# A change to a kernel

A Trainium2 kernel in raw Bass. Each change is traced through the code before it is run; then its result is given, and at the end why.

## The inputs

From the reference program:

~~~python
kernel_name = 'mk_recurrent_d1_jaxref_r8_b968c3'
_drawn_inputs = setup_inputs
def setup_inputs(seed: int=0):
    np.random.seed(seed)
    _w = jnp.asarray
    def _L0_attn_setup():
        import jax, jax.numpy as jnp
        import numpy as np
        H, P, N, DM = (32, 64, 64, 128)
        DI = H * P
        TH = H * (N // 2)
        DPROJ = 2 * DI + 2 * N + H + TH + H
        def _rms(x, w, eps=1e-05):
            return x * jax.lax.rsqrt(jnp.mean(x * x, -1, keepdims=True) + eps) * w
        key = jax.random.key(seed)
        ks = jax.random.split(key, 5)
        return {'u': jax.random.normal(ks[0], (2, 256, DM), jnp.float32), 'in_proj_w': jax.random.normal(ks[1], (DPROJ, DM), jnp.float32) * (1.0 / np.sqrt(DM)), 'dt_bias': jax.random.normal(ks[2], (H,), jnp.float32), 'A_log': jnp.log(jax.random.uniform(ks[3], (H,), jnp.float32, 1.0, 16.0)), 'D': jnp.ones((H,), jnp.float32), 'B_norm_w': jnp.ones((N,), jnp.float32), 'C_norm_w': jnp.ones((N,), jnp.float32), 'B_bias': jnp.ones((H, N), jnp.float32), 'C_bias': jnp.ones((H, N), jnp.float32), 'norm_w': jnp.ones((DI,), jnp.float32), 'out_proj_w': jax.random.normal(ks[4], (DM, DI), jnp.float32) * (1.0 / np.sqrt(DI))}
    _L0_attn_in = _L0_attn_setup()
    def _L0_ffn_setup():
        import jax, jax.numpy as jnp
        import numpy as np
        FP8_E4M3_MAX = 448.0
        def fake_quant_fp8(t):
            amax = jnp.max(jnp.abs(t))
            scale = FP8_E4M3_MAX / jnp.maximum(amax, 1e-12)
            q = (t * scale).astype(jnp.float8_e4m3fn).astype(jnp.float32)
            return q / scale
        key = jax.random.key(seed)
        k1, k2, k3 = jax.random.split(key, 3)
        d_in, d_out = (128, 128)
        x = jax.random.normal(k1, (4, 1024, d_in), dtype=jnp.float32)
        weight = jax.random.normal(k2, (d_out, d_in), dtype=jnp.float32) * (1.0 / np.sqrt(d_in))
        bias = jax.random.normal(k3, (d_out,), dtype=jnp.float32) * 0.01
        return {'x': x, 'weight': weight, 'bias': bias}
    _L0_ffn_in = _L0_ffn_setup()
    _d = {'L0_attn_u': _L0_attn_in['u'], 'L0_attn_in_proj_w': _L0_attn_in['in_proj_w'], 'L0_attn_dt_bias': _L0_attn_in['dt_bias'], 'L0_attn_A_log': _L0_attn_in['A_log'], 'L0_attn_D': _L0_attn_in['D'], 'L0_attn_B_norm_w': _L0_attn_in['B_norm_w'], 'L0_attn_C_norm_w': _L0_attn_in['C_norm_w'], 'L0_attn_B_bias': _L0_attn_in['B_bias'], 'L0_attn_C_bias': _L0_attn_in['C_bias'], 'L0_attn_norm_w': _L0_attn_in['norm_w'], 'L0_attn_out_proj_w': _L0_attn_in['out_proj_w'], 'L0_ffn_weight': _L0_ffn_in['weight'], 'L0_ffn_bias': _L0_ffn_in['bias']}
    _x0 = _d['L0_attn_u']
    _d['L0_attn_u'] = jax.random.normal(jax.random.fold_in(jax.random.key(seed), 1), (4, 1024, 128), dtype=_x0.dtype)
    del _x0
    return _d
def setup_inputs(seed=0):
    import zlib
    import numpy as np
    out = dict(_drawn_inputs(seed))
    spreads = {'L0_attn_D': (1.0, 0.6),
     'L0_attn_B_norm_w': (1.0, 0.6),
     'L0_attn_C_norm_w': (1.0, 0.6),
     'L0_attn_B_bias': (1.0, 0.6),
     'L0_attn_C_bias': (1.0, 0.6),
     'L0_attn_norm_w': (1.0, 0.2)}
    factors = {'L0_ffn_bias': 8.0}
    for name, (base, spread) in spreads.items():
        noise = np.random.default_rng([zlib.crc32(name.encode()), seed]).standard_normal(out[name].shape)
        drawn = base * np.exp(spread * noise) if base else spread * noise
        out[name] = jnp.asarray(drawn.astype(out[name].dtype))
    for name, factor in factors.items():
        out[name] = (out[name] * factor).astype(out[name].dtype)
    return out
~~~

## The kernel

This version passes the check below. Parts that the changes do not touch are left out, as marked.

~~~python
from contextlib import ExitStack
import concourse.bass as bass
from concourse import mybir
F32 = mybir.dt.float32
BF16 = mybir.dt.bfloat16
FP8 = mybir.dt.float8e4
ALU = mybir.AluOpType
ACT = mybir.ActivationFunctionType
AX = mybir.AxisListType
P = 128
H, HD, N, DM = 32, 64, 64, 128
DI = H * HD
BATCH, L = 4, 1024
TOK = BATCH * L
NC = TOK // P
CS = 4
ST = CS * P
NS = TOK // ST
NQ = H // 4
NP = H // 2
SPB = L // ST
EPS = 1e-5
# ... lines 23 to 27 left out
def bcast(ap, shape):
    return ap.to_broadcast(shape)
def prepare(nc, keep, dram, scratch):
    u, w_in, dt_bias, a_log, d_skip, b_norm, c_norm, b_bias, c_bias, norm_w, w_out, ffn_w, ffn_b = dram
    xn_d, tc_d, bc_d = scratch
    K = keep
    with ExitStack() as ctx:
        def sb(name, shape, dt=F32):
            return ctx.enter_context(nc.sbuf_tensor(name, shape, dt))
        def sem(name):
            return ctx.enter_context(nc.semaphore(name))
        ps = [ctx.enter_context(nc.psum_tensor(f"a_ps{i}", [P, 512], F32)) for i in range(7)]
        ps_bf = ctx.enter_context(nc.psum_tensor("a_psbf", [P, 4, P], BF16))
        big = sb("a_big", [P, NC * P])
        tmp = sb("a_tmp", [P, NC * P])
        xnT = sb("a_xnT", [P, TOK])
        tcT = sb("a_tcT", [P, TOK])
        ones = K["ones"]
        one_row = sb("a_one_row", [P, 1024])
        stage2 = sb("a_stage2", [P, 11 * P])
# ... lines 48 to 50 left out
        rowb = sb("a_rowb", [P, 3 * H + P + 2 * N])
# ... lines 52 to 54 left out
        mats = sb("a_mats", [P, 3, P])
        st32 = sb("a_st32", [P, 8, 2 * NC])
        cb1 = sb("a_cb1", [H, N])
# ... lines 58 to 69 stand in the diff
        w_v = sem("a_w_v")
        w_a = sem("a_w_a")
# ... lines 72 to 77 stand in the diff
        for_act = sem("a_for_act")
        a_m = sem("a_a_m")
        block = ctx.enter_context(nc.Block())
        zx_nat = tmp[:].rearrange("p (a m) -> p a m", a=NC)
        wo_nat = tcT[:, 0:DI]
        ident = K["ident"]
        @block.sync
        def _(sp):
            sp.dma_start(big[:].rearrange("p (c m) -> p c m", c=NC),
                         u.rearrange("b (c p) m -> p (b c) m", p=P)).then_inc(loaded[0], 16)
            sp.dma_start(zx_nat, w_in[0:2 * DI].rearrange("(a p) m -> p a m", p=P)).then_inc(loaded[1], 16)
            o = 2 * DI
            sp.dma_start(stage2[:, 0:P], w_in[o:o + P]).then_inc(loaded[2], 16)
            o += P
            sp.dma_start(stage2[0:H, 9 * P:10 * P], w_in[o:o + H]).then_inc(loaded[2], 16)
            sp.dma_start(stage2[:, P:9 * P].rearrange("p (a m) -> p a m", a=8),
                         w_in[o + H:o + H + 1024].rearrange("(a p) m -> p a m", p=P)).then_inc(loaded[2], 16)
            sp.dma_start(stage2[H:2 * H, 9 * P:10 * P], w_in[o + H + 1024:o + 2 * H + 1024]).then_inc(loaded[2], 16)
            sp.dma_start(stage2[:, 10 * P:11 * P], ffn_w).then_inc(loaded[2], 16)
            sp.dma_start(wo_nat, w_out).then_inc(loaded[3], 16)
            sp.dma_start(prm[0:16, :], norm_w.rearrange("(a p) -> a p", p=P)).then_inc(loaded[4], 16)
            for i, bias in enumerate((b_bias, c_bias)):
                r = 16 + 32 * i
                sp.dma_start(prm[r:r + 16, :], bias.rearrange("(q a) n -> q (a n)", a=2)).then_inc(loaded[4], 16)
                src = bias.rearrange("(q a) (f j) -> q a f j", a=2, f=2)
                dst = prm[r + 16:r + 32, :].rearrange("q (a f j) -> q a f j", a=2, f=2)
                for f in range(2):
# ... lines 105 to 110 stand in the diff
                at += n
            sp.wait_ge(v_m, 2)
            sp.dma_start(xn_d.rearrange("s p t -> p s t"), xnT[:].rearrange("p (s t) -> p s t", s=NS)).then_inc(stored, 16)
            sp.dma_start(tc_d.rearrange("s p t -> p s t"), tcT[:].rearrange("p (s t) -> p s t", s=NS)).then_inc(stored, 16)
            sp.wait_ge(v_m, 5)
            sp.dma_start(bc_d.rearrange("s p t -> p s t"), tmp[:].rearrange("p (s t) -> p s t", s=NS)).then_inc(stored, 16)
            sp.wait_ge(stored, 48)
        @block.gpsimd
        def _(pool):
            n = [0]
            def link(ins):
# ... lines 122 to 132 stand in the diff
            link(nc.gpsimd.memset(K["zeros_bf"][:], 0.0))
            link(nc.gpsimd.memset(mats[:], 0.0))
            link(nc.gpsimd.affine_select(out=mats[:, 0, :], in_=one_row[:, 0:P], compare_op=ALU.is_ge, fill=0.0, base=0,
# ... lines 136 to 149 left out
            link(nc.gpsimd.memset(K["cols"][:, 0:1], PI / 2))
            link(nc.gpsimd.memset(K["cols"][:, 1:2], MAGIC))
            link(nc.gpsimd.memset(K["goes_on"][:], 1.0))
# ... lines 153 to 159 stand in the diff
        groups.append([stage2[:, 0:P], stage2[0:2 * H, 9 * P:10 * P], stage2[:, 10 * P:11 * P], prm[0:80, :]])
        for g in range(2):
            groups.append([stage2[:, (1 + 4 * g + i) * P:(2 + 4 * g + i) * P] for i in range(4)])
        for g in range(4):
            groups.append([wo_nat[:, (4 * g + i) * P:(4 * g + i + 1) * P] for i in range(4)])
        groups.append([cbn[:, :]])
# ... lines 166 to 177 stand in the diff
                    pe.wait_ge(w_v if g % 2 == 0 else w_a, (g - 4) // 2 + 1)
                for i, src in enumerate(srcs):
# ... lines 180 to 185 stand in the diff
            pe.wait_ge(w_a, NG // 2)
            for g in range(8):
                if g >= 4:
                    pe.wait_ge(w_v if g % 2 == 0 else w_a, NG // 2 + (g - 4) // 2 + 1)
                for i in range(4):
# ... lines 191 to 203 stand in the diff
                        last = nc.tensor.matmul(ps[g % 4][:, i * P:i * P + P], xnT[:, c * P:c * P + P], wbc[:],
                                                start=True, stop=True)
                    else:
                        c = 8 * (g - 8) + i
                        last = nc.tensor.matmul(ps[g % 4][:, i * 64:i * 64 + 64], xnT[:, c * P:c * P + P], wdl[:],
# ... lines 209 to 222 stand in the diff
                last.then_inc(w_t, 1)
            pe.wait_ge(v_m, 5)
            for c in range(NC):
                last = nc.tensor.matmul(ps[c // 16][:, (c % 16) * H:(c % 16 + 1) * H], tmp[:, c * P:c * P + P], cbT[:],
                                        start=True, stop=True)
            last.then_inc(pe_m, 1)
            pe.wait_ge(v_m, 6)
# ... lines 230 to 232 left out
            last.then_inc(pe_m, 1)
            pe.wait_ge(v_m, 7)
# ... lines 235 to 238 left out
            last.then_inc(pe_m, 1)
            pe.wait_ge(v_m, 8)
            for g in range(8):
                if g >= 1:
                    pe.wait_ge(v_m, 8 + g)
                for i in range(4):
                    last = nc.tensor.transpose(ps_bf[0:3 * H, i, :], cum3[:, 4 * g + i, :], K["ident_bf"][:])
                last.then_inc(pe_m, 1)
# ... lines 247 to 257 left out
        def _(dve):
            n = [0]
            def link(ins):
                n[0] += 1
                ins.then_inc(dch, 1)
                dve.wait_ge(dch, n[0])
            def rsqrt_refined(r, v, t):
                link(nc.vector.tensor_tensor(t, r, r, ALU.mult))
                link(nc.vector.tensor_tensor(t, t, v, ALU.mult))
                link(nc.vector.tensor_scalar(t, t, -0.5, 1.5, ALU.mult, ALU.add))
                link(nc.vector.tensor_tensor(r, r, t, ALU.mult))
# ... lines 269 to 275 stand in the diff
                if g == 10:
                    nc.vector.tensor_scalar(K["w_th"][:, 512:1024], b[:], 0.15915494309189535, None, ALU.mult).then_inc(w_v, 1)
                elif g in (12, 14):
# ... lines 279 to 282 left out
                    dve.sem_inc(w_v, 1)
                else:
                    outs = weight_out(g, nc.vector.tensor_copy)
# ... lines 286 to 315 stand in the diff
                link(nc.vector.tensor_tensor_scan(tcT[:, b * L:(b + 1) * L], one_row[:], xnT[:, b * L:(b + 1) * L],
                                                  0.0, ALU.mult, ALU.add))
            dve.sem_inc(v_m, 1)
            link(nc.vector.tensor_copy(K["sel_pair"][:].rearrange("k (h d) -> k h d", d=64),
                                       bcast(K["sel"][:].unsqueeze(2), [3 * H, H, 64])))
# ... lines 321 to 348 stand in the diff
            dve.wait_ge(a_m, 2)
# ... lines 350 to 367 stand in the diff
            link(nc.vector.tensor_tensor(v3[0], dlv[:, :, 0:H], one_h(0), ALU.add))
            link(nc.vector.tensor_scalar(s[1][:], s[0][:], -1.0, None, ALU.mult))
            link(nc.vector.tensor_tensor(s[1][:], s[1][:], s[0][:], ALU.min))
            nc.vector.tensor_copy(v3[3], dlv[:, :, H:2 * H]).then_inc(for_act, 1)
            dve.wait_ge(a_m, 3)
# ... lines 373 to 401 stand in the diff
                link(nc.vector.tensor_tensor(K["dec"][:, a:b], ps[4 + i][:], s[0][:, a:b], ALU.subtract))
            dt3 = K["dtot"][:].rearrange("p (c r) -> p c r", r=NP)
            for i in range(2):
                for j in range(2):
                    q = slice(64 * j, 64 * j + 64)
                    link(nc.vector.tensor_copy(dt3[q, 16 * i:16 * i + 16, :],
                                               ps[4 + i][q, :].rearrange("p (c r j) -> p c r j", r=NP, j=2)[:, :, :, j]))
            c0 = s[0][:].rearrange("p (c h) -> p c h", h=H)
            for i in range(3):
                part = cum3[:, :, H * i:H * i + H]
                link(nc.vector.tensor_copy(part, c0))
# ... lines 413 to 419 stand in the diff
                link(nc.vector.tensor_tensor(s[3][:, a:b], s[3][:, a:b], ps[i][:], ALU.mult))
            cc3 = K["cc"][:].rearrange("p (c h) -> p c h", h=H)
# ... lines 422 to 428 stand in the diff
        def _(act):
            n = [0]
            def link(ins):
# ... lines 432 to 438 stand in the diff
                if g == 9:
                    nc.scalar.mul(K["w_th"][:, 0:512], b[:], 0.15915494309189535).then_inc(w_a, 1)
                elif g in (11, 13):
                    act.wait_ge(w_v, 5)
                    a0 = 4 * (g - 11)
                    for i in range(4):
                        link(nc.scalar.activation(K["w_o"][:, (a0 + i) * P:(a0 + i + 1) * P], b[:, i * P:i * P + P],
                                                  ACT.Copy, scale=K["prmT"][:, a0 + i:a0 + i + 1]))
# ... lines 447 to 472 stand in the diff
def units(nc, K, scratch):
    xn_d, tc_d, bc_d = scratch
    with ExitStack() as ctx:
        def sb(name, shape, dt=F32):
            return ctx.enter_context(nc.sbuf_tensor(name, shape, dt))
        def sem(name):
            return ctx.enter_context(nc.semaphore(name))
        def bank(name):
            return ctx.enter_context(nc.psum_tensor(name, [P, 512], F32))
# ... lines 482 to 489 left out
        xns = sb("xns", [P, ST])
# ... lines 491 to 510 left out
        tc_loaded, xn_loaded, bc_loaded, z_loaded = sem("tc_loaded"), sem("xn_loaded"), sem("bc_loaded"), sem("z_loaded")
        dup = [sem("dup0"), sem("dup1")]
        u_ready, bt_ready, x_ready, eb_ready = sem("u_ready"), sem("bt_ready"), sem("x_ready"), sem("eb_ready")
        st_ready, z_ready, out_ready, ssq_ready = sem("st_ready"), sem("z_ready"), sem("out_ready"), sem("ssq_ready")
        d_ready, s_ready, y_ready = sem("d_ready"), sem("s_ready"), sem("y_ready")
        e_ready, m_ready = sem("e_ready"), sem("m_ready")
        rounded, turned, absd = sem("rounded"), sem("turned"), sem("absd")
        sin_ready = sem("sin_ready")
        part_ready, rot_ready = sem("part_ready"), sem("rot_ready")
        ebs_ready, ce_ready = sem("ebs_ready"), sem("ce_ready")
        xk_ready, bw_ready = sem("xk_ready"), sem("bw_ready")
        th_ready, sz_ready, yt_ready, sq_ready = sem("th_ready"), sem("sz_ready"), sem("yt_ready"), sem("sq_ready")
# ... lines 523 to 528 stand in the diff
        T1, T2, T3, T4, T8 = NQ, 2 * NQ, 3 * NQ, 4 * NQ, 8 * NQ
        @block.sync
        def _(sp):
# ... lines 532 to 548 left out
            sp.dma_start(xns[:], xn_d[0]).then_inc(xn_loaded, 16)
# ... lines 550 to 574 left out
        def _(pe):
# ... lines 576 to 587 left out
                    last = nc.tensor.transpose(R[p][:, c * P:c * P + P], rot[:, q % 2, p, 0, c * P:c * P + P], K["ident"][:])
# ... lines 589 to 642 left out
            with pe.Fori(0, NS) as t:
                for q in range(NQ):
# ... lines 645 to 648 left out
                    pe.wait_ge(bw_ready, at(T2, t, 2 * q + 1))
                    angles(q + 2)
                    if q == 0:
                        pe.wait_ge(ssq_taken, at(1, t, 0))
                    exponents(t, q, t, 2)
                    scores(t, q, 2)
                    pe.wait_ge(bw_ready, at(T2, t, 2 * q + 2))
# ... lines 656 to 661 left out
                                                        start=True, stop=True)
                    last.then_inc(st_ready, 1)
# ... lines 664 to 669 stand in the diff
                    x_by_token((q + 1) % NQ, 0)
                    row_exponents(t, q, 1)
                    if q > 0:
                        project(t, q - 1, (0, 1))
                    pe.wait_ge(hch, at(9 * NQ, t, 9 * q + 9))
                    x_by_token((q + 1) % NQ, 1)
# ... lines 676 to 679 left out
                    for p in range(2):
                        pe.wait_ge(xk_ready, at(T2, t, 2 * q + 2 + p + 1))
                        w = K["w_zx"][:, (2 * q + p) * P:(2 * q + p + 1) * P]
                        nc.tensor.matmul(R[p][:], w, xnz[:], start=True, stop=True).then_inc(z_ready, 1)
                    for p in range(2):
                        pe.wait_ge(m_ready, at(T4, t, 4 * q + 2 * p + 2))
                        pe.wait_ge(ce_ready, at(T2, t, 2 * q + p + 1))
                        pe.wait_ge(yt_ready, at(T2, t, 2 * q - 1 + p))
                        for c in range(CS):
                            k = slice(c * P, c * P + P)
                            nc.tensor.matmul(Yp[p][:, k], xc[:, par, c, 128 * p:128 * p + 128], K["ident"][:],
                                             start=True, stop=False, is_transpose=True, skip_group_check=True)
# ... lines 692 to 701 left out
                    for p in range(2):
                        pe.wait_ge(sz_ready, at(T2, t, 2 * q + p + 1))
# ... lines 704 to 707 left out
                project(t, NQ - 1, range(CS))
                pe.wait_ge(sqa_ready, at(T2, t, T2))
                pe.wait_ge(e_ready, at(T4, t, T4 + 2))
                for c in range(CS):
                    last = nc.tensor.matmul(Dp[:, c:c + 1], sqa[:, c * P:c * P + P], K["ones"][:, 0:1],
                                            start=True, stop=True)
# ... lines 714 to 720 stand in the diff
                dve.wait_ge(sin_ready, at(T3, t, 3 * q))
                nc.vector.scalar_tensor_tensor(out=ang[:], in0=rnd[:], scalar=MAGIC, in1=R[0][:],
                                               op0=ALU.subtract, op1=ALU.subtract).then_inc(turned, 1)
            def x_scaled(t, q, tt, i):
                dve.wait_ge(x_ready, at(T2, t, 2 * q + i + 1))
                dve.wait_ge(y_ready, at(T2, t, 2 * q - 2))
                for dst, f in ((xk, "kk"), (xc, "cc")):
# ... lines 728 to 732 left out
                last.then_inc(xk_ready, 1)
            def rotation(t, q, p, w, f):
                pair = (q % NQ) * 2 + p
                col = K["prmT"][:, 16 * (1 + 2 * w + f) + pair:16 * (1 + 2 * w + f) + pair + 1]
                if w == 0 and f == 0:
                    dve.wait_ge(dup[p], t * (DUP * NQ) + DUP * (q + 1))
                    if q % NQ == 0 and p == 0:
                        dve.wait_ge(bc_loaded, (t + (q // NQ + 1)) * BC_LOADS)
# ... lines 741 to 769 left out
            with dve.Fori(0, NS) as t:
                def state(q, c):
                    dve.wait_ge(hch, at(9 * NQ, t, 9 * q + 1 + 2 * c))
                    for p in range(2):
                        dst = hs[:, c + 1, p, :] if c < CS - 1 else K["carry"][:, 2 * q + p, :]
# ... lines 775 to 777 left out
                for q in range(NQ):
# ... lines 779 to 801 left out
                    for p in range(2):
                        dve.wait_ge(th_ready, at(T2, t, 2 * q + p + 1))
                        nc.vector.scalar_tensor_tensor(out=th[:, p, :], in0=th[:, p, :], scalar=1.0, in1=R[p][:],
                                                       op0=ALU.add, op1=ALU.mult).then_inc(sz_ready, 1)
                    for p in range(2):
                        dve.wait_ge(sz_ready, at(T2, t, 2 * q + p + 1))
                        dve.wait_ge(y_ready, at(T2, t, 2 * q + p + 1))
                        dve.wait_ge(out_ready, at(T1, t, q))
# ... lines 810 to 815 stand in the diff
                nc.vector.tensor_copy(K["ssq"][:, bass.ds(t * CS, CS)], Dp[:, 0:CS]).then_inc(ssq_taken, 1)
                dve.wait_ge(out_ready, at(T1, t, T1))
                nc.vector.tensor_copy(K["s_acc"][:, bass.ds(t * ST, ST)], Op[:]).then_inc(acc_done, 1)
        @block.scalar
        def _(act):
            for s in (rounded, sin_ready, absd, e_ready, ebs_ready, th_ready, sq_ready):
                act.sem_inc(s, 1)
# ... lines 823 to 826 left out
            def sines(t, q, first=False):
                act.wait_ge(turned, at(T1, t, q + 1))
                nc.scalar.activation(rnd[:], ang[:], ACT.Abs).then_inc(absd, 1)
                if not first:
                    for p in range(2):
                        act.wait_ge(dup[p], t * (DUP * NQ) + DUP * q)
                nc.scalar.activation(tri[:, 0, :], ang[:], ACT.Sin, scale=TWO_PI).then_inc(sin_ready, 1)
                nc.scalar.activation(tri[:, 1, :], ang[:], ACT.Sin, scale=-TWO_PI).then_inc(sin_ready, 1)
                act.wait_ge(absd, at(T1, t, q + 1))
                act.wait_ge(part_ready, at(T8, t, 8 * q))
                nc.scalar.activation(tri[:, 2, :], rnd[:], ACT.Sin, scale=-TWO_PI, bias=K["cols"][:, 0:1]).then_inc(sin_ready, 1)
# ... lines 838 to 870 left out
        def _(pool):
# ... lines 872 to 887 left out
            with pool.Fori(0, NS) as t:
                pool.wait_ge(ssq_ready, at(1, t, 0))
                for q in range(NQ):
# ... lines 891 to 899 left out
                    for p in range(2):
                        pool.wait_ge(sq_ready, at(T2, t, 2 * q + p + 1))
                        pool.wait_ge(sqa_ready, at(T2, t, 2 * q + p))
                        nc.gpsimd.tensor_tensor(sqa[:], sqa[:], sq[:, p, :], ALU.add).then_inc(sqa_ready, 1)
def finish(nc, K, u, xn_d, out):
    with ExitStack() as ctx:
        def sb(name, shape, dt=F32):
            return ctx.enter_context(nc.sbuf_tensor(name, shape, dt))
        def sem(name):
            return ctx.enter_context(nc.semaphore(name))
        ps = [ctx.enter_context(nc.psum_tensor(f"f_ps{i}", [P, 512], F32)) for i in range(2)]
# ... lines 911 to 921 left out
        th = sb("f_th", [P, 2, ST])
        sr = sb("f_sr", [P, 2, ST])
# ... lines 924 to 929 stand in the diff
        scales_done = sem("f_scales")
        scaled = sem("f_scaled")
        xq_ready, g_ready, gate_done, th_done = sem("f_xq"), sem("f_g"), sem("f_gate_done"), sem("f_th_done")
        sr_done, prod_done, o_ready = sem("f_sr_done"), sem("f_prod_done"), sem("f_o_ready")
# ... lines 934 to 938 left out
        def _(sp):
# ... lines 940 to 942 left out
            for t in range(NS):
                if t >= AHEAD:
                    sp.wait_ge(o_ready, t - AHEAD + 1)
                sp.dma_start(xn[:, t % AHEAD, :], xn_d[t]).then_inc(loaded[t % AHEAD], 16)
                sp.dma_start(v4(xin[:, t % AHEAD, :]), u_v[t]).then_inc(loaded[t % AHEAD], 16)
                if t >= AHEAD - 1:
                    store(t - AHEAD + 1)
            for t in range(NS - AHEAD + 1, NS):
                store(t)
            for i in range(2):
# ... lines 953 to 958 stand in the diff
                    pe.wait_ge(gate_done, t - 1)
                for c in range(CS):
                    last = nc.tensor.matmul(ps[t % 2][:, c * P:c * P + P], xq[:, t % 2, c * P:c * P + P], wq[:], start=True, stop=True)
                last.then_inc(g_ready, 1)
        @block.scalar
        def _(act):
            act.wait_ge(for_act, 1)
            nc.scalar.activation(r[:, 1, :], r[:, 0, :], ACT.Sqrt).then_inc(root_done, 1)
            act.wait_ge(scales_done, 1)
            nc.scalar.activation(wv[:, 0, :], K["w_ffn"][:], ACT.Copy, scale=sc[:, 1:2]).then_inc(scaled, 1)
            nc.scalar.activation(wv[:, 1, :], K["w_ffn"][:], ACT.Abs, scale=sc[:, 1:2]).then_inc(scaled, 1)
            for t in range(NS + 1):
                if t < NS:
                    act.wait_ge(loaded[t % AHEAD], 32 * (t // AHEAD + 1))
                    if t >= 2:
                        act.wait_ge(xq_ready, t)
                    nc.scalar.activation(v[:, t % 2, :], xn[:, t % AHEAD, :], ACT.Copy, scale=sc[:, 0:1]).then_inc(scaled, 1)
                    nc.scalar.activation(mag[:, t % 2, :], xn[:, t % AHEAD, :], ACT.Abs, scale=sc[:, 0:1]).then_inc(scaled, 1)
                if t >= 1:
# ... lines 978 to 980 left out
                    nc.scalar.activation(th[:, (t - 1) % 2, :], gate[:, (t - 1) % 2, :], ACT.Tanh, scale=0.5).then_inc(th_done, 1)
        @block.vector
        def _(dve):
            n = [0]
            def link(ins):
                n[0] += 1
                ins.then_inc(chain, 1)
# ... lines 988 to 994 stand in the diff
            link(nc.vector.reciprocal(sc[:, 2:4], sc[:, 0:2]))
            link(nc.vector.tensor_tensor(sc[:, 4:5], sc[:, 2:3], sc[:, 3:4], ALU.mult))
            dve.wait_ge(root_done, 1)
            link(nc.vector.reciprocal(r[:, 2, :], r[:, 1, :]))
# ... lines 999 to 1003 left out
            dve.sem_inc(scales_done, 1)
            def quantise(dst, x, mg, m):
# ... lines 1006 to 1011 left out
                nc.vector.scalar_tensor_tensor(out=dst, in0=half[:, 0:m], scalar=2.0, in1=small[:, 0:m],
                                               op0=ALU.mult, op1=ALU.add).then_inc(xq_ready, 1)
# ... lines 1014 to 1041 left out
        def _(pool):
            pool.wait_ge(scales_done, 2)
            for t in range(NS + 1):
                if t < NS:
                    if t >= 2:
                        pool.wait_ge(o_ready, t - 1)
                    nc.gpsimd.tensor_tensor(v4(sr[:, t % 2, :]), v4(K["s_acc"][:, t * ST:(t + 1) * ST]),
                                            bcast(r[:, 2, t * CS:(t + 1) * CS].unsqueeze(2), [P, CS, P]), ALU.mult).then_inc(sr_done, 1)
                if t >= 1:
                    i = (t - 1) % 2
                    pool.wait_ge(prod_done, t)
                    pool.wait_ge(loaded[(t - 1) % AHEAD], 32 * ((t - 1) // AHEAD + 1))
                    if t >= 3:
                        pool.wait_ge(stored[i], 16 * ((t - 1) // 2))
                    nc.gpsimd.tensor_tensor(o[:, i, :], sr[:, i, :], xin[:, (t - 1) % AHEAD, :], ALU.add).then_inc(o_ready, 1)
def program(nc, dram, out):
    scratch = [nc.dram_tensor(n, [NS, P, ST], F32, kind="Internal").ap() for n in ("xn_t", "tc_t", "bc_t")]
# ... lines 1059 to 1065 stand in the diff
        prepare(nc, K, dram, scratch)
        units(nc, K, scratch)
        finish(nc, K, dram[0], scratch[0], out)
NAMES = ["u", "in_proj_w", "dt_bias", "A_log", "D", "B_norm_w", "C_norm_w", "B_bias", "C_bias", "norm_w", "out_proj_w"]
def kernel(**inputs):
# ... lines 1071 to 1075 left out
    for name in ["L0_attn_" + n for n in NAMES] + ["L0_ffn_weight", "L0_ffn_bias"]:
        a = np.ascontiguousarray(inputs[name])
        arrays["in_" + name] = a
        dram.append(nc.dram_tensor("in_" + name, a.shape, mybir.dt.from_np(a.dtype), kind="ExternalInput").ap())
# ... lines 1080 to 1082 left out
~~~

## The check

Each version is built for the chip and then run in the instruction-level simulator with its race detector on. The run must end, and the outputs must be finite and agree with the reference within bounds. A version can fail by a data race, a semaphore race, a deadlock, NaN or inf, wrong values, a read of memory that it has not written, or a refusal by the build. The simulator fills memory that was never written with NaN and refuses most reads of bytes that still belong to an earlier tile.

## Change 1, to the kernel above

~~~diff
--- before.py
+++ after.py
@@ -58,12 +58,12 @@
         cbs = sb("a_cbs", [H, 1])
         cbs2 = sb("a_cbs2", [H, P])
         cbb = sb("a_cbb", [P, H])
-        am = sb("a_am", [P, 2])
-        am2 = sb("a_am2", [2, 2])
+        wnc = sb("a_wnc", [P, 1])
         s = [sb(f"a_s{i}", [P, NC * H]) for i in range(4)]
         dl = sb("a_dl", [P, NC * 2 * H])
         cum3 = sb("a_cum3", [P, NC, 3 * H], BF16)
         loaded = [sem(f"a_loaded{i}") for i in range(5)]
+        ident_ready = sem("a_ident_ready")
         consts = sem("a_consts")
         xn_done = sem("a_xn_done")
         w_t = sem("a_w_t")
@@ -72,6 +72,7 @@
         stored = sem("a_stored")
         dch = sem("a_dch")
         ach = sem("a_ach")
+        centred, squared = sem("a_centred"), sem("a_squared")
         pch = sem("a_pch")
         pe_m = sem("a_pe_m")
         v_m = sem("a_v_m")
@@ -105,6 +106,8 @@
                     sp.dma_start(dst[:, :, f, :], src[:, :, 1 - f, :]).then_inc(loaded[4], 16)
             sp.dma_start(cbn[:, 0:N], c_bias).then_inc(loaded[4], 16)
             sp.dma_start(cbn[:, N:2 * N], b_bias).then_inc(loaded[4], 16)
+            for i, v in enumerate((b_norm, c_norm)):
+                sp.dma_start(wnc[N * i:N * i + N, :], v.rearrange("(n a) -> n a", a=1)).then_inc(loaded[4], 16)
             at = 0
             for v, n in ((dt_bias, H), (a_log, H), (d_skip, H), (ffn_b, P), (b_norm, N), (c_norm, N)):
                 sp.dma_start(row[0:1, at:at + n], v.rearrange("(a n) -> a n", a=1)).then_inc(loaded[4], 16)
@@ -122,11 +125,12 @@
                 n[0] += 1
                 ins.then_inc(pch, 1)
                 pool.wait_ge(pch, n[0])
-            link(nc.gpsimd.memset(ones[:], 1.0))
-            link(nc.gpsimd.memset(one_row[:], 1.0))
             link(nc.gpsimd.memset(ident[:], 0.0))
             link(nc.gpsimd.affine_select(out=ident[:], in_=ident[:], compare_op=ALU.not_equal, fill=1.0, base=0,
                                          pattern=[[-1, P]], channel_multiplier=1))
+            pool.sem_inc(ident_ready, 1)
+            link(nc.gpsimd.memset(ones[:], 1.0))
+            link(nc.gpsimd.memset(one_row[:], 1.0))
             link(nc.gpsimd.memset(K["ident_bf"][:], 0.0))
             link(nc.gpsimd.affine_select(out=K["ident_bf"][:], in_=K["ident_bf"][:], compare_op=ALU.not_equal, fill=1.0,
                                          base=0, pattern=[[-1, P]], channel_multiplier=1))
@@ -153,7 +157,7 @@
             for i in range(BATCH):
                 link(nc.gpsimd.memset(K["goes_on"][:, SPB * i:SPB * i + 1], 0.0))
             link(nc.gpsimd.memset(K["carry"][:], 0.0))
-            nc.gpsimd.memset(am2[:], 0.0).then_inc(consts, 1)
+            pool.sem_inc(consts, 1)
         groups = []
         for g in range(8):
             groups.append([zx_nat[:, 4 * g + i, :] for i in range(4)])
@@ -166,12 +170,12 @@
         NG = len(groups)
         @block.tensor
         def _(pe):
-            pe.wait_ge(consts, 1)
+            pe.wait_ge(ident_ready, 1)
             pe.wait_ge(loaded[1], 16)
             for g, srcs in enumerate(groups):
                 if g == 8:
                     pe.wait_ge(loaded[2], 80)
-                    pe.wait_ge(loaded[4], 16 * 15)
+                    pe.wait_ge(loaded[4], 16 * 17)
                 if g == 11:
                     pe.wait_ge(loaded[3], 16)
                 if g >= 4:
@@ -180,6 +184,7 @@
                     r = src.shape[0]
                     last = nc.tensor.transpose(ps[g % 4][:, i * P:i * P + r], src, ident[0:r, 0:r])
                 last.then_inc(w_t, 1)
+            pe.wait_ge(consts, 1)
             nc.tensor.matmul(ps[4][:, 0:row.shape[1]], one_row[0:1, 0:P], row[0:1, :], start=True, stop=True).then_inc(pe_m, 1)
             pe.wait_ge(xn_done, 1)
             pe.wait_ge(w_v, NG // 2)
@@ -191,13 +196,12 @@
                     c = 4 * g + i
                     last = nc.tensor.transpose(ps[g % 4][:, i * P:i * P + P], big[:, c * P:c * P + P], ident[:])
                 last.then_inc(w_t, 1)
-            pe.wait_ge(v_m, 1)
-            nc.tensor.transpose(ps[5][0:2, 0:P], am[:, 0:2], ident[:]).then_inc(pe_m, 1)
             pe.wait_ge(w_v, NG // 2 + 4)
             pe.wait_ge(w_a, NG // 2 + 4)
             for g in range(12):
                 if g >= 4:
-                    pe.wait_ge(w_v if g % 2 == 0 else w_a, NG // 2 + 4 + (g - 4) // 2 + 1)
+                    pe.wait_ge(w_v, NG // 2 + g + 1)
+                    pe.wait_ge(w_a, NG // 2 + g + 1)
                 for i in range(4 if g < 8 else 8):
                     if g < 8:
                         c = 4 * g + i
@@ -209,14 +213,13 @@
                                                 start=True, stop=True)
                 last.then_inc(w_t, 1)
             pe.wait_ge(v_m, 3)
-            nc.tensor.matmul(ps[6][:, 0:2], ones[0:2, 0:P], am2[0:2, 0:2], start=True, stop=True)
             nc.tensor.matmul(ps[6][:, 64:64 + H], cbs2[:, :], ident[0:H, 0:H], start=True, stop=True).then_inc(pe_m, 1)
             pe.wait_ge(v_m, 4)
-            pe.wait_ge(w_v, NG // 2 + 10)
-            pe.wait_ge(w_a, NG // 2 + 10)
+            pe.wait_ge(w_v, NG // 2 + 14)
+            pe.wait_ge(w_a, NG // 2 + 14)
             for g in range(8):
                 if g >= 4:
-                    pe.wait_ge(w_v if g % 2 == 0 else w_a, NG // 2 + 10 + (g - 4) // 2 + 1)
+                    pe.wait_ge(w_v if g % 2 == 0 else w_a, NG // 2 + 14 + (g - 4) // 2 + 1)
                 for i in range(4):
                     c = 4 * g + i
                     last = nc.tensor.transpose(ps[g % 4][:, i * P:i * P + P], big[:, c * P:c * P + P], ident[:])
@@ -269,7 +272,20 @@
             big3 = big[:].rearrange("p (c m) -> p c m", c=NC)
             tmp3 = tmp[:].rearrange("p (c m) -> p c m", c=NC)
             st = [st32[:, i, 0:NC] for i in range(8)]
-            dve.wait_ge(consts, 1)
+            dve.wait_ge(loaded[0], 16)
+            NB = L // P
+            for i in range(BATCH):
+                k = slice(NB * i, NB * i + NB)
+                link(nc.vector.tensor_reduce(st[0][:, k], big3[:, k], AX.X, ALU.add))
+                link(nc.vector.tensor_scalar(st[0][:, k], st[0][:, k], 1.0 / DM, None, ALU.mult))
+                nc.vector.tensor_tensor(big3[:, k], big3[:, k], bcast(st[0][:, k].unsqueeze(2), [P, NB, DM]),
+                                        ALU.subtract).then_inc(centred, 1)
+            xnT3 = xnT[:].rearrange("p (c m) -> p c m", c=NC)
+            for i in range(BATCH):
+                dve.wait_ge(squared, i + 1)
+                link(nc.vector.tensor_reduce(st[1][:, NB * i:NB * i + NB], xnT3[:, NB * i:NB * i + NB], AX.X, ALU.add))
+            link(nc.vector.tensor_scalar(st[1], st[1], 1.0 / DM, EPS, ALU.mult, ALU.add))
+            dve.sem_inc(for_act, 1)
             for g in range(0, NG, 2):
                 dve.wait_ge(w_t, g + 1)
                 b = ps[g % 4]
@@ -286,30 +302,18 @@
                     for o in outs[:-1]:
                         link(o)
                     outs[-1].then_inc(w_v, 1)
-            dve.wait_ge(w_v, NG // 2)
-            dve.wait_ge(loaded[0], 16)
-            link(nc.vector.tensor_reduce(st[0], big3, AX.X, ALU.add))
-            link(nc.vector.tensor_scalar(st[0], st[0], 1.0 / DM, None, ALU.mult))
-            dve.wait_ge(w_a, NG // 2)
-            link(nc.vector.tensor_tensor(big3, big3, bcast(st[0].unsqueeze(2), [P, NC, DM]), ALU.subtract))
-            link(nc.vector.tensor_tensor(tmp3, big3, big3, ALU.mult))
-            link(nc.vector.tensor_reduce(st[1], tmp3, AX.X, ALU.add))
-            link(nc.vector.tensor_scalar(st[1], st[1], 1.0 / DM, EPS, ALU.mult, ALU.add))
-            dve.sem_inc(for_act, 1)
             dve.wait_ge(a_m, 1)
             link(nc.vector.reciprocal(st[3], st[2]))
             rsqrt_refined(st[3], st[1], st[5])
             link(nc.vector.tensor_tensor(big3, big3, bcast(st[3].unsqueeze(2), [P, NC, DM]), ALU.mult))
             dve.sem_inc(xn_done, 1)
-            link(nc.vector.tensor_reduce(am[:, 0:1], big[:], AX.X, ALU.max))
-            link(nc.vector.tensor_reduce(st[6][:, 0:1], big[:], AX.X, ALU.min))
-            link(nc.vector.tensor_reduce(am[:, 1:2], stage2[:, 10 * P:11 * P], AX.X, ALU.max))
-            link(nc.vector.tensor_reduce(st[6][:, 1:2], stage2[:, 10 * P:11 * P], AX.X, ALU.min))
-            link(nc.vector.tensor_scalar(st[6][:, 0:2], st[6][:, 0:2], -1.0, None, ALU.mult))
-            nc.vector.tensor_tensor(am[:, 0:2], am[:, 0:2], st[6][:, 0:2], ALU.max).then_inc(v_m, 1)
+            link(nc.vector.tensor_reduce(K["mags"][:, 2 * NS:2 * NS + 1], stage2[:, 10 * P:11 * P], AX.X, ALU.max))
+            link(nc.vector.tensor_reduce(K["mags"][:, 2 * NS + 1:2 * NS + 2], stage2[:, 10 * P:11 * P], AX.X, ALU.min))
+            dve.sem_inc(v_m, 1)
             for g in range(0, 8, 2):
                 dve.wait_ge(w_t, NG + g + 1)
                 nc.vector.tensor_copy(xnT[:, 512 * g:512 * g + 512], ps[g % 4][:]).then_inc(w_v, 1)
+            dve.wait_ge(consts, 1)
             dve.wait_ge(w_a, NG // 2 + 4)
             dve.wait_ge(w_v, NG // 2 + 4)
             for b in range(BATCH):
@@ -321,28 +325,24 @@
             dve.wait_ge(pe_m, 1)
             link(nc.vector.tensor_copy(rowb[:], ps[4][:, 0:row.shape[1]]))
             link(nc.vector.tensor_copy(K["d_ffnb"][:], rowb[:, 3 * H:3 * H + P]))
-            dve.wait_ge(pe_m, 2)
-            link(nc.vector.tensor_reduce(st[6][0:2, 2:3], ps[5][0:2, 0:P], AX.X, ALU.max))
-            link(nc.vector.tensor_scalar(am2[0:2, 0:2], ident[0:2, 0:2], st[6][0:2, 2:3], None, ALU.mult))
             link(nc.vector.tensor_tensor(cb1[:], cbn[:, 0:N], cbn[:, N:2 * N], ALU.mult))
             link(nc.vector.tensor_reduce(cbs[:], cb1[:], AX.X, ALU.add))
             nc.vector.tensor_copy(cbs2[:], bcast(cbs[:], [H, P])).then_inc(v_m, 1)
             dlv = dl[:].rearrange("p (c k) -> p c k", k=64)
-            for g in range(0, 12, 2):
+            for g in range(12):
                 dve.wait_ge(w_t, NG + 8 + g + 1)
                 if g < 8:
+                    dve.wait_ge(w_a, NG // 2 + 4 + g + 1)
                     nc.vector.tensor_copy(big[:, 512 * g:512 * g + 512], ps[g % 4][:]).then_inc(w_v, 1)
-                else:
+                elif g % 2 == 0:
                     nc.vector.tensor_copy(dl[:, 512 * (g - 8):512 * (g - 7)], ps[g % 4][:]).then_inc(w_v, 1)
-            dve.wait_ge(pe_m, 3)
-            link(nc.vector.tensor_copy(K["amax"][:], ps[6][:, 0:2]))
+            dve.wait_ge(pe_m, 2)
             link(nc.vector.tensor_copy(cbb[:], ps[6][:, 64:64 + H]))
-            dve.wait_ge(w_a, NG // 2 + 10)
-            dve.wait_ge(w_v, NG // 2 + 10)
+            dve.wait_ge(w_a, NG // 2 + 14)
+            dve.wait_ge(w_v, NG // 2 + 14)
             big64 = big[:].rearrange("p (g n) -> p g n", n=N)
             tmp64 = tmp[:].rearrange("p (g n) -> p g n", n=N)
             v64, r64, t64 = st32[:, 1, :], st32[:, 3, :], st32[:, 5, :]
-            link(nc.vector.tensor_tensor(tmp[:], big[:], big[:], ALU.mult))
             link(nc.vector.tensor_reduce(v64, tmp64, AX.X, ALU.add))
             link(nc.vector.tensor_scalar(v64, v64, 1.0 / N, EPS, ALU.mult, ALU.add))
             dve.sem_inc(for_act, 1)
@@ -350,18 +350,21 @@
             link(nc.vector.reciprocal(r64, st32[:, 2, :]))
             rsqrt_refined(r64, v64, t64)
             link(nc.vector.tensor_tensor(big64, big64, bcast(r64.unsqueeze(2), [P, 2 * NC, N]), ALU.mult))
-            wn = rowb[:, 3 * H + P:3 * H + 2 * P].unsqueeze(1)
-            link(nc.vector.tensor_tensor(big3, big3, bcast(wn, [P, NC, P]), ALU.mult))
+            dve.sem_inc(v_m, 1)
+            wbw = rowb[:, 3 * H + P:3 * H + P + N]
+            link(nc.vector.tensor_tensor(wbw, wbw, rowb[:, 3 * H + P + N:3 * H + 2 * P], ALU.mult))
             pr = tcT[:, 0:NC * N].rearrange("p (c n) -> p c n", n=N)
             dve.wait_ge(stored, 32)
             link(nc.vector.tensor_tensor(pr, big3[:, :, 0:N], big3[:, :, N:2 * N], ALU.mult))
-            link(nc.vector.tensor_reduce(st[0], pr, AX.X, ALU.add))
-            dve.sem_inc(v_m, 1)
             for g in range(0, 8, 2):
                 dve.wait_ge(w_t, NG + 20 + g + 1)
-                nc.vector.tensor_copy(tmp[:, 512 * g:512 * g + 512], ps[g % 4][:]).then_inc(w_v, 1)
-            dve.wait_ge(w_a, NG // 2 + 14)
-            dve.wait_ge(w_v, NG // 2 + 14)
+                nc.vector.tensor_scalar(tmp[:, 512 * g:512 * g + 512], ps[g % 4][:], wnc[:, 0:1], None, ALU.mult).then_inc(w_v, 1)
+                if g == 2:
+                    link(nc.vector.tensor_tensor(pr, pr, bcast(wbw.unsqueeze(1), [P, NC, N]), ALU.mult))
+                if g == 6:
+                    link(nc.vector.tensor_reduce(st[0], pr, AX.X, ALU.add))
+            dve.wait_ge(w_a, NG // 2 + 18)
+            dve.wait_ge(w_v, NG // 2 + 18)
             dve.sem_inc(v_m, 1)
             v3 = [x[:].rearrange("p (c h) -> p c h", h=H) for x in s]
             one_h = lambda a: bcast(rowb[:, a * H:(a + 1) * H].unsqueeze(1), [P, NC, H])
@@ -373,29 +376,29 @@
             link(nc.vector.tensor_scalar(s[2][:], s[1][:], 1.0, None, ALU.add))
             nc.vector.tensor_copy(K["kk"][:], s[2][:]).then_inc(for_act, 1)
             link(nc.vector.tensor_scalar(K["dec"][:], s[2][:], -1.0, None, ALU.add))
+            dve.sem_inc(for_act, 1)
             link(nc.vector.tensor_tensor(s[1][:], s[1][:], K["dec"][:], ALU.subtract))
-            link(nc.vector.reciprocal(K["dec"][:], s[2][:]))
-            link(nc.vector.tensor_tensor(s[1][:], s[1][:], K["dec"][:], ALU.mult))
             link(nc.vector.tensor_scalar(s[0][:], s[0][:], 0.0, None, ALU.max))
-            link(nc.vector.tensor_tensor(s[0][:], s[0][:], s[1][:], ALU.add))
-            dve.wait_ge(a_m, 4)
-            link(nc.vector.tensor_tensor(s[0][:], s[0][:], K["kk"][:], ALU.add))
             link(nc.vector.tensor_scalar(s[3][:], s[3][:], 1.0, None, ALU.add))
             link(nc.vector.reciprocal(s[3][:], s[3][:]))
+            dve.wait_ge(a_m, 4)
+            link(nc.vector.tensor_tensor(s[1][:], s[1][:], s[2][:], ALU.mult))
+            link(nc.vector.tensor_tensor(s[0][:], s[0][:], s[1][:], ALU.add))
+            link(nc.vector.tensor_tensor(s[0][:], s[0][:], K["kk"][:], ALU.add))
             link(nc.vector.tensor_tensor(K["kk"][:], s[3][:], s[0][:], ALU.mult))
             link(nc.vector.tensor_scalar(s[1][:], s[3][:], -1.0, 1.0, ALU.mult, ALU.add))
             link(nc.vector.tensor_tensor(s[1][:], s[1][:], s[0][:], ALU.mult))
             link(nc.vector.tensor_scalar(s[0][:], s[0][:], -1.0, None, ALU.mult))
             link(nc.vector.tensor_tensor(v3[2], v3[0], one_h(1), ALU.mult))
             dve.sem_inc(v_m, 1)
-            dve.wait_ge(pe_m, 4)
+            dve.wait_ge(pe_m, 3)
             for i in range(2):
                 o = v3[3][:, 16 * i:16 * i + 16, :]
                 link(nc.vector.tensor_tensor(o, ps[i][:].rearrange("p (c h) -> p c h", h=H),
                                              bcast(st[0][:, 16 * i:16 * i + 16].unsqueeze(2), [P, 16, H]), ALU.add))
             link(nc.vector.tensor_tensor(v3[3], v3[3], bcast(cbb[:].unsqueeze(1), [P, NC, H]), ALU.add))
             dve.sem_inc(v_m, 1)
-            dve.wait_ge(pe_m, 5)
+            dve.wait_ge(pe_m, 4)
             for i in range(2):
                 a, b = 512 * i, 512 * i + 512
                 link(nc.vector.tensor_copy(s[0][:, a:b], ps[2 + i][:]))
@@ -413,7 +416,7 @@
                 if i < 2:
                     link(nc.vector.tensor_tensor(c0, c0, part, ALU.subtract))
             dve.sem_inc(v_m, 1)
-            dve.wait_ge(pe_m, 6)
+            dve.wait_ge(pe_m, 5)
             for i in range(2):
                 a, b = 512 * i, 512 * i + 512
                 link(nc.vector.tensor_tensor(K["kk"][:, a:b], K["kk"][:, a:b], ps[i][:], ALU.add))
@@ -422,7 +425,7 @@
             link(nc.vector.tensor_scalar(s[3][:], s[3][:], -1.0, None, ALU.mult))
             link(nc.vector.tensor_tensor(cc3, v3[3], one_h(2), ALU.add))
             for g in range(8):
-                dve.wait_ge(pe_m, 7 + g)
+                dve.wait_ge(pe_m, 6 + g)
                 nc.vector.tensor_copy(K["cumT"][:, 512 * g:512 * g + 512],
                                       ps_bf[0:3 * H].rearrange("p c t -> p (c t)")).then_inc(v_m, 1)
         @block.scalar
@@ -432,7 +435,9 @@
                 n[0] += 1
                 ins.then_inc(ach, 1)
                 act.wait_ge(ach, n[0])
-            act.wait_ge(consts, 1)
+            for i in range(BATCH):
+                act.wait_ge(centred, i + 1)
+                nc.scalar.activation(xnT[:, i * L:(i + 1) * L], big[:, i * L:(i + 1) * L], ACT.Square).then_inc(squared, 1)
             for g in range(1, NG, 2):
                 act.wait_ge(w_t, g + 1)
                 b = ps[g % 4]
@@ -447,26 +452,31 @@
                     act.sem_inc(w_a, 1)
                 else:
                     weight_out(g, nc.scalar.copy)[0].then_inc(w_a, 1)
-            act.wait_ge(for_act, 1)
-            nc.scalar.activation(st32[:, 2, 0:NC], st32[:, 1, 0:NC], ACT.Sqrt).then_inc(a_m, 1)
+                if g == 1:
+                    act.wait_ge(for_act, 1)
+                    nc.scalar.activation(st32[:, 2, 0:NC], st32[:, 1, 0:NC], ACT.Sqrt).then_inc(a_m, 1)
             for g in range(1, 8, 2):
                 act.wait_ge(w_t, NG + g + 1)
                 nc.scalar.copy(xnT[:, 512 * g:512 * g + 512], ps[g % 4][:]).then_inc(w_a, 1)
-            for g in range(1, 12, 2):
+            for g in range(12):
                 act.wait_ge(w_t, NG + 8 + g + 1)
-                dst = big[:, 512 * g:512 * g + 512] if g < 8 else dl[:, 512 * (g - 8):512 * (g - 7)]
-                nc.scalar.copy(dst, ps[g % 4][:]).then_inc(w_a, 1)
+                if g < 8:
+                    nc.scalar.activation(tmp[:, 512 * g:512 * g + 512], ps[g % 4][:], ACT.Square).then_inc(w_a, 1)
+                elif g % 2 == 1:
+                    nc.scalar.copy(dl[:, 512 * (g - 8):512 * (g - 7)], ps[g % 4][:]).then_inc(w_a, 1)
             act.wait_ge(for_act, 2)
             nc.scalar.activation(st32[:, 2, :], st32[:, 1, :], ACT.Sqrt).then_inc(a_m, 1)
             for g in range(1, 8, 2):
                 act.wait_ge(w_t, NG + 20 + g + 1)
-                nc.scalar.copy(tmp[:, 512 * g:512 * g + 512], ps[g % 4][:]).then_inc(w_a, 1)
+                nc.scalar.activation(tmp[:, 512 * g:512 * g + 512], ps[g % 4][:], ACT.Copy, scale=wnc[:, 0:1]).then_inc(w_a, 1)
             act.wait_ge(for_act, 3)
             link(nc.scalar.activation(rowb[:, H:2 * H], rowb[:, H:2 * H], ACT.Exp))
             link(nc.scalar.activation(s[3][:], s[3][:], ACT.Exp, scale=-1.0))
             nc.scalar.activation(s[1][:], s[1][:], ACT.Exp).then_inc(a_m, 1)
             act.wait_ge(for_act, 4)
-            nc.scalar.activation(K["kk"][:], K["kk"][:], ACT.Ln).then_inc(a_m, 1)
+            link(nc.scalar.activation(K["kk"][:], K["kk"][:], ACT.Ln))
+            act.wait_ge(for_act, 5)
+            nc.scalar.activation(s[2][:], K["kk"][:], ACT.Exp, scale=-1.0).then_inc(a_m, 1)
             act.wait_ge(v_m, 8)
             link(nc.scalar.activation(K["dec"][:], K["dec"][:], ACT.Exp))
             link(nc.scalar.activation(K["dtot"][:], K["dtot"][:], ACT.Exp))
@@ -523,6 +533,7 @@
         sqa_ready = sem("sqa_ready")
         hch = sem("hch")
         acc_done, ssq_taken = sem("acc_done"), sem("ssq_taken")
+        mags_done = sem("mags_done")
         block = ctx.enter_context(nc.Block())
         def at(per, t, k):
             return t * per + max(k, 0) + 1
@@ -664,6 +675,8 @@
                     exponents(t, q, t, 3)
                     scores(t, q, 3)
                     row_exponents(t, q, 0)
+                    if q == NQ - 2:
+                        pe.wait_ge(mags_done, at(2, t, 2))
                     if q == NQ - 1:
                         pe.wait_ge(xn_loaded, (t + 2) * 16)
                     pe.wait_ge(turned, at(T1, t, q + 3))
@@ -714,7 +727,7 @@
                 last.then_inc(ssq_ready, 1)
         @block.vector
         def _(dve):
-            for s in (turned, bw_ready, m_ready, xk_ready, hch, part_ready, sz_ready, yt_ready, acc_done, ssq_taken):
+            for s in (turned, bw_ready, m_ready, xk_ready, hch, part_ready, sz_ready, yt_ready, acc_done, ssq_taken, mags_done):
                 dve.sem_inc(s, 1)
             def angles(t, q):
                 dve.wait_ge(rounded, at(T1, t, q + 1))
@@ -810,6 +823,10 @@
                         dve.wait_ge(sq_ready, at(T2, t, 2 * q))
                         nc.vector.tensor_tensor(yT[:, p, :], Yp[p][:], th[:, p, :], ALU.mult).then_inc(yt_ready, 1)
                     b_decayed(t, q + 1, tn)
+                    if q == 2:
+                        dve.wait_ge(xn_loaded, (t + 1) * 16)
+                        for i, op in enumerate((ALU.max, ALU.min)):
+                            nc.vector.tensor_reduce(K["mags"][:, bass.ds(t * 2 + i, 1)], xns[:], AX.X, op).then_inc(mags_done, 1)
                     scores(t, q + 1, 0)
                     scores(t, q + 1, 1)
                 dve.wait_ge(ssq_ready, at(1, t, 1))
@@ -924,6 +941,9 @@
         o = sb("f_o", [P, 2, ST])
         sc = sb("f_sc", [P, 6])
         r = sb("f_r", [P, 4, NC])
+        am = sb("f_am", [P, 2])
+        am2 = sb("f_am2", [2, 3])
+        am_ready, am_out = sem("f_am_ready"), sem("f_am_out")
         loaded = [sem(f"f_loaded{i}") for i in range(AHEAD)]
         stored = [sem("f_st0"), sem("f_st1")]
         chain, for_act, root_done = sem("f_chain"), sem("f_for_act"), sem("f_root_done")
@@ -953,6 +973,10 @@
                 sp.wait_ge(stored[i], 16 * (NS // 2))
         @block.tensor
         def _(pe):
+            pe.wait_ge(am_ready, 1)
+            nc.tensor.transpose(ps[0][0:2, 0:P], am[:], K["ident"][:]).then_inc(am_out, 1)
+            pe.wait_ge(am_ready, 2)
+            nc.tensor.matmul(ps[1][:, 0:2], K["ones"][0:2, 0:P], am2[:, 0:2], start=True, stop=True).then_inc(am_out, 1)
             for t in range(NS):
                 pe.wait_ge(xq_ready, t + 2)
                 if t >= 2:
@@ -988,7 +1012,18 @@
                 dve.wait_ge(chain, n[0])
             link(nc.vector.tensor_scalar(r[:, 0, :], K["ssq"][:], 0.25 / DI, EPS, ALU.mult, ALU.add))
             dve.sem_inc(for_act, 1)
-            link(nc.vector.tensor_scalar(sc[:, 0:2], K["amax"][:], 1e-12, None, ALU.max))
+            mx = K["mags"][:].rearrange("p (t i) -> p i t", i=2)
+            link(nc.vector.tensor_scalar(mx[:, 1, :], mx[:, 1, :], -1.0, None, ALU.mult))
+            link(nc.vector.tensor_tensor(mx[:, 0, :], mx[:, 0, :], mx[:, 1, :], ALU.max))
+            link(nc.vector.tensor_reduce(am[:, 0:1], mx[:, 0, 0:NS], AX.X, ALU.max))
+            link(nc.vector.tensor_copy(am[:, 1:2], mx[:, 0, NS:NS + 1]))
+            dve.sem_inc(am_ready, 1)
+            dve.wait_ge(am_out, 1)
+            link(nc.vector.tensor_reduce(am2[:, 2:3], ps[0][0:2, 0:P], AX.X, ALU.max))
+            link(nc.vector.tensor_scalar(am2[:, 0:2], K["ident"][0:2, 0:2], am2[:, 2:3], None, ALU.mult))
+            dve.sem_inc(am_ready, 1)
+            dve.wait_ge(am_out, 2)
+            link(nc.vector.tensor_scalar(sc[:, 0:2], ps[1][:, 0:2], 1e-12, None, ALU.max))
             link(nc.vector.reciprocal(sc[:, 0:2], sc[:, 0:2]))
             link(nc.vector.tensor_scalar(sc[:, 0:2], sc[:, 0:2], FP8_MAX, None, ALU.mult))
             dve.sem_inc(scales_done, 1)
@@ -1059,7 +1094,7 @@
     with ExitStack() as ctx:
         shapes = dict(ident=[P, P], ones=[P, P], w_zx=[P, 2 * DI], w_th=[P, H * 32], w_o=[P, DI], w_ffn=[P, P], prmT=[P, 80],
                       cols=[P, 2], goes_on=[P, NS], carry=[P, NP, HD], s_acc=[P, TOK], kk=[P, NC * H], cc=[P, NC * H],
-                      dec=[P, NC * H], dtot=[P, NC * NP], ssq=[P, NC], amax=[P, 2], d_ffnb=[P, P])
+                      dec=[P, NC * H], dtot=[P, NC * NP], ssq=[P, NC], mags=[P, 2 * NS + 2], d_ffnb=[P, P])
         K = {n: ctx.enter_context(nc.sbuf_tensor("k_" + n, s, F32)) for n, s in shapes.items()}
         for n, s in dict(ident_bf=[P, P], zeros_bf=[P, P], mask=[P, ST], sel=[3 * H, H], sel_pair=[3 * H, NP * P], nsel=[3 * H, H], cumT=[3 * H, TOK]).items():
             K[n] = ctx.enter_context(nc.sbuf_tensor("k_" + n, s, BF16))
~~~

### Trace

1. The hunks, in order.
- 58: `am`, `am2` leave `prepare`; `wnc` [P,1] and `ident_ready` are new.
- 72: semaphores `centred`, `squared`.
- 105: two DMAs into `wnc` on `loaded[4]`.
- 122, 153: `ident` is built first and raises `ident_ready`; `consts` becomes a bare `sem_inc`.
- 166, 180: PE starts on `ident_ready`; `loaded[4]` 15→17 DMAs; `consts` wait before the `ps[4]` matmul.
- 191, 209: `ps[5]` transpose and `am2` matmul removed (one `pe_m` fewer); `w_v`/`w_a` thresholds renumbered.
- 269, 286: DVE centring and variance move to the front, through `xnT`; weight max/min go to `K["mags"]`; `consts` wait moves later.
- 321: DVE copies all 8 projection banks after ACT; square into `tmp` removed.
- 350: `v_m` 4 earlier; norm weights folded through `wnc` and `wbw`.
- 373 to 422: softplus reordered, a fifth `for_act`, `pe_m` waits lowered by one.
- 432, 447: ACT squares, Sqrt after g=1, scaled copies, `Exp(-kk)` into `s[2]`.
- 523 to 810: `mags_done`; DVE reduces `xns` at q=2; PE waits at q=NQ-2.
- 924 to 988: `am`, `am2`, cross-partition max in `finish` through `ps[0]`, `ps[1]`.
- 1059: `amax` replaced by `mags` [P,18].

2. Counts. Groups: 8+1+2+4+1 = 16 = NG, NG//2 = 8. `loaded[4]`: 1 + 2×(1+2) + 2 + 2 + 6 = 17, so `16 * 17` means all landed. `wnc` readers follow `w_t` ≥ 37, after that PE wait.

3. Front of DVE and ACT, i = 0..3. DVE waits `loaded[0]`, links reduce and scale, and the subtract raises `centred`. ACT waits `centred` ≥ i+1, reads `big[:, i*1024:(i+1)*1024]` (chunks 8i..8i+7), writes `xnT`, raises `squared`. DVE reduces `xnT3` after `squared` ≥ i+1. The later scaling of `big3` therefore follows all four squares. The copies over `xnT` wait `w_t` ≥ 17, which follows `xn_done`. No cycle: ACT at g=1 waits `for_act` 1, raised before DVE's weight loop.

4. Removed `consts` waits. DVE's first printed use of a Pool constant is the scan on `one_row`, after the moved wait. ACT's printed lines before `v_m` read none. DVE reads `stage2` after waiting on `w_t` ≥ 15, which implies `loaded[2]` 80. The bodies of `weight_out` and g in (12, 14) are left out.

5. Projection phase. Both counters start at 12. ACT raises `w_a` to 13..20 for g=0..7, 21 for g=9, 22 for g=11. DVE raises `w_v` to 13..20, 21 for g=8, 22 for g=10. PE at g waits both ≥ 9+g: g=4 →13 (readers of g=0 done), g=8 →17, g=11 →20 (g=7). DVE at g<8 waits `w_a` ≥ 13+g, so the two engines never read one bank together; the Trainium skill, "PSUM — Partial Sum Buffer", states that read against read collides too. The next phase waits 22 on both, then g=4 →23, g=5 →23, g=7 →24, and the end total 26 = NG//2+18. Every value is reached.

6. Writes to `tmp` and `big`. ACT's squares overwrite `zx_nat` after PE's weight transposes, ordered by `w_t` ≥ 25. DVE reads `tmp64` after `w_a` ≥ 22. The scaled copies into `tmp` follow `v_m` 4, raised after the linked reduce. `big` is overwritten after `w_t` ≥ 25; PE's transposes of it ended at `w_t` 24.

7. `pe_m` and `v_m`. `pe_m`: 1 row matmul, 2 `cbs2`, 3, 4, 5, then 6+g; the new waits 2, 3, 4, 5, 6+g match. `v_m` keeps its count: 1 weight reduce, 2 scans, 3 `cbs2`, 4 scaling, 5, 6, 7, 8. After `v_m` 4 both PE and DVE only read `big`. `pr` overwrites `tcT` after `stored` ≥ 32; the third store needs `v_m` 5, so 32 is unambiguous.

8. Arithmetic of the folded weights. `wbw` = b_norm·c_norm, so Σ(B·C·wbw) equals the old product of weighted halves. After the transpose the partition is the feature, and `wnc` holds b_norm on 0..63, c_norm on 64..127. `tmp` written at g=6 without a link is covered by `w_v` ≥ 26.

9. Softplus. `for_act` 4 rides on the copy of `s[2]` to `kk`; the linked `dec = s2 - 1` is DVE's last read of `s[2]`, then `dve.sem_inc(for_act, 1)` gives 5. Could 5 arrive before 4? The link waits for an instruction queued behind the copy on a strict FIFO queue, and each wait names a total. ACT overwrites `s[2]` only after 5, with exp(-ln s2) = 1/s2; DVE reads it and `kk` after `a_m` 4. The formula is unchanged.

10. `mags_done` counts. One pre-increment, two per t: after trip t the value is 2t+3, and `at(2, t, 2)` = 2t+3. DVE issues them at q=2, PE waits at q=6, so no cycle appears. Columns 2t, 2t+1 reach 15; 16 and 17 come from `prepare`.

11. Does the reload of `xns` respect the new DVE read? The single buffer must be reloaded with t+1 before PE's `xn_loaded` wait at q=7, whose `x_by_token(0, ·)` needs it. PE's last reads of the old contents are the `x_by_token(7, ·)` calls at q=6, and the new PE wait sits just ahead of them in that trip. A reload gated on those matmuls is then ordered behind the DVE reads through PE. The SP wait itself is left out. `xn_loaded` ≥ (t+1)·16 at q=2 cannot be met by a later load, since load t+1 follows `mags_done`.

12. Operand legality of the register-offset reduce: fp32 SBUF in, [P,1] SBUF out with `bass.ds`, two different columns, no read of each other's output. Both are VectorE SBUF operands along the free axis.

13. `finish`. `mx` is [P,2,9]; row 1 is negated, the max gives |x|max, columns 0..7 for `xn`, 8 for the weight. max|xn| is the same in the transposed layout. `am` → `am_ready` 1 → transpose to `ps[0][0:2]` → `am_out` 1 → reduce, diagonal in `am2[:, 0:2]` → `am_ready` 2 → matmul to `ps[1][:, 0:2]` → `am_out` 2. All partitions start at 0. PE's later writes to `ps[0]`, `ps[1]` wait `xq_ready` ≥ 2, raised by DVE after the linked read of `ps[1]`. `K["mags"]` crosses blocks under one name; the line that opens the block of `finish` is left out.

14. Weighing. No wait is unreachable, no bank has two unordered users, every new name has a writer before its first read, and the arithmetic matches. The riskiest new access is the DVE read of `xns` against its reload, closed by `pe.wait_ge(mags_done, at(2, t, 2))` provided the unprinted SP wait hangs on PE's later matmuls; second is the pair of `for_act` increments. The forecast is a pass.

Verdict before the run: it passes the check (chance of passing: 77 in 100).

### Result

The version passed the check.

## Why change 1 passed

A near version failed with a data race:

~~~text
PsumBankConflict: PSUM bank conflict (core 0): DVE READ(a_ps0) and the earlier Activation READ(a_ps0) both use PSUM bank 0, partitions 0-31, and nothing orders them: the earlier instruction is Activation instruction #24 and engine DVE is only synchronized with Activation instructions through #23.
Prior Instruction I-847 : ACT Activation wait:S[a_w_t]>=25 out=[dt.float32@a_tmp_set:[[4096, 128], [1, 512]]] in=[dt.float32@a_ps0_set:[[512, 128], [1, 512]], 0, 1, 0] func=ActivationFunctionType.Square  update:S[a_w_a]++1
[cut]
~~~

From that version to this one:

~~~diff
--- before.py
+++ after.py
@@ -333,4 +333,5 @@
                 dve.wait_ge(w_t, NG + 8 + g + 1)
                 if g < 8:
+                    dve.wait_ge(w_a, NG // 2 + 4 + g + 1)
                     nc.vector.tensor_copy(big[:, 512 * g:512 * g + 512], ps[g % 4][:]).then_inc(w_v, 1)
                 elif g % 2 == 0:
~~~

The change turns the projection loop from one reader per PSUM bank into two. Both engines now run `for g in range(12)`, and for g < 8 each reads `ps[g % 4]`: ACT squares it into `tmp`, DVE copies it into `big`. In the passing kernel DVE took even g and ACT odd g, so each fill of a bank had one reader.

The near version released both readers on the same count. At g = 0 that count is NG + 8 + 0 + 1 = 25, the `S[a_w_t]>=25` of I-847, the Square reading `a_ps0`; the message names a DVE read of that bank with nothing ordering the two. The rule comes from the message and agrees with the Trainium skill, "PSUM — Partial Sum Buffer": two engines on one bank and quadrant collide, read against read included, with an error status and wrong data on trn2.

The line `dve.wait_ge(w_a, NG // 2 + 4 + g + 1)` closes it. `w_a` stands at 12 on entry, and the Square of trip g carries the increment to 13 + g, so DVE's copy starts after it completes. PE refills the bank only when both counters reach `NG // 2 + g + 1`, 13 at g = 4. A chip run of either version: not run.

The trace in hindsight. The forecast was right. Step 5 decided it: it found the second reader per bank and the `w_a` ≥ 13+g wait, the line the near version lacked. Step 14 ranked the `xns` read as riskiest instead of this bank.

Step 13 holds on `xq_ready`: the call sites of `quantise` are left out, but `quantise` is defined in DVE's block after the linked read of `ps[1]`, so its increment can only be issued after that read. Step 1 miscounts in "all 8 projection banks": there are four banks, `ps[g % 4]`, and DVE copies eight fills of them.

Steps 4, 11 and 13 rested on left-out lines: `weight_out`, the SP reload of `xns`, the line that opens the block of `finish`. The pass settles these for the simulator's race detector only.

To carry over. When a change gives a PSUM bank a second reading engine, check for a semaphore wait between the two readers, since a shared wait on the producer does not order them. Then check that the refill of the bank waits for both.
